# A change to a kernel

A Trainium2 kernel in raw Bass. Each change is traced through the code before it is run; then its result is given, and at the end why.

## The kernel

This version passes the check below. Parts that the changes do not touch are left out, as marked.

~~~python
from contextlib import ExitStack
import numpy as np
import concourse.bass as bass
from concourse import mybir
F32 = mybir.dt.float32
F16 = mybir.dt.float16
BF16 = mybir.dt.bfloat16
I32 = mybir.dt.int32
ALU = mybir.AluOpType
ACT = mybir.ActivationFunctionType
AX = mybir.AxisListType
P = 128
B, T, D = 4, 1024, 128
H, DH = 16, 8
TOK = B * T
NT = TOK // P
TT = T // P
HEADS = B * H
CH = 512
NCH = TOK // CH
LN_EPS = 1e-5
# ... lines 22 to 26 left out
MAX_PARTS = 2
PROD = SPLIT * SPLIT * DH
ONES_ROW = 96
RING = 4
# ... lines 31 to 37 left out
FW = 5 * F0 + D
class Chain:
    def __init__(self, eng, sem, base=0):
        self.eng, self.sem, self.n = eng, sem, base
    def __call__(self, ins):
        ins.then_inc(self.sem, 1)
        self.n = self.n + 1
        self.eng.wait_ge(self.sem, self.n)
class Mem:
    def __init__(self, nc, ctx, tag):
        self.nc, self.ctx, self.tag, self.sems = nc, ctx, tag, []
    def sb(self, name, shape, dt=F32):
        return self.ctx.enter_context(self.nc.sbuf_tensor(f"{self.tag}_{name}", shape, dt))
    def ps(self, name, shape, dt=F32):
        return self.ctx.enter_context(self.nc.psum_tensor(f"{self.tag}_{name}", shape, dt))
    def sem(self, name):
        self.sems.append(self.ctx.enter_context(self.nc.semaphore(f"{self.tag}_{name}")))
        return self.sems[-1]
    def clear_sems(self):
        nums = sorted(s.num for s in self.sems)
        starts = [n for n in nums if n - 1 not in nums]
        ends = [n + 1 for n in nums if n + 1 not in nums]
        with self.nc.Block() as block:
            @block.gpsimd
# ... lines 62 to 189 stand in the diff
    link(nc.vector.tensor_tensor(eq[:], score[:], top[:].unsqueeze(2).broadcast_to([P, NT, n]), ALU.is_equal))
    link(nc.vector.tensor_tensor(pref[:], eq[:], rank[:].unsqueeze(1).broadcast_to([P, NT, n]), ALU.mult))
    link(nc.vector.tensor_reduce(eq[:, :, 0], pref[:], AX.X, ALU.max))
    link(nc.vector.tensor_tensor(onehot[:], pref[:], eq[:, :, 0:1].broadcast_to([P, NT, n]), ALU.is_equal))
def load_ffn0(m, w, sem):
    wr = m.sb("wr", [P, E0])
    br = m.sb("br", [P, E0])
# ... lines 197 to 201 left out
    def load(eng):
        eng.dma_start(wr[:], w["Wr"]).then_inc(sem, 16)
        eng.dma_start(br[:], w["br"].unsqueeze(0).broadcast_to([P, E0])).then_inc(sem, 16)
# ... lines 205 to 207 left out
    return (wr, br, pick), consts, load
# ... lines 209 to 215 left out
FFN1_LOADS = 16 * 2
class Start:
    def __init__(self, m, nc, pairs, V, stacks, f0w, be1, be2, pick, x_parts, x_tiles, loads):
        self.nc, self.pick, self.be1, self.be2 = nc, pick, be1, be2
        self.x_parts, self.x_tiles, self.loads = x_parts, x_tiles, loads
# ... lines 221 to 228 left out
        self.bias = kf[0:64, n1:n1 + nb].rearrange("p (e f) -> p e f", e=E0)
        self.bias_high = q.bitcast(F16)[0:64, 4 * n1:4 * n1 + nb].rearrange("p (e f) -> p e f", e=E0)
        self.biases = f0w[:].rearrange("p (e f) -> p e f", e=E0)[:, :, 4 * F0:]
        self.x_in = [m.sem(f"x_in{c}") for c in range(NCH)]
        self.raw_in = [m.sem(f"raw_in{i}") for i in range(len(pairs))]
        self.high_done, self.low_done, self.bias_in, self.zeroed, self.bias_done, self.picked, self.bias_low = (
            m.sem(x) for x in ("w_high", "w_low", "bias_in", "b_zeroed", "b_high", "picked", "b_low"))
    def load(self, sp):
        def rows(c):
            sp.dma_start(self.x_tiles[c], self.x_parts[c]).then_inc(self.x_in[c], 16)
# ... lines 239 to 247 left out
        for i, (home, src, _, _) in enumerate(self.pairs):
            sp.dma_start(home, src).then_inc(self.raw_in[i], 16)
        for p in (0, 32):
            sp.dma_start(self.bias[p:p + 1, :, 0:F0], self.be1.unsqueeze(0)).then_inc(self.bias_in, 16)
            sp.dma_start(self.bias[p:p + 1, :, F0:], self.be2.unsqueeze(0)).then_inc(self.bias_in, 16)
# ... lines 253 to 260 left out
    def high(self, act, i):
        home, _, high, _ = self.pairs[i]
        act.wait_ge(self.raw_in[i], 16)
        self.nc.scalar.activation(high, home, ACT.Copy, scale=WSCALE).then_inc(self.high_done, 1)
# ... lines 265 to 270 left out
    def low(self, dve, i):
        home, _, high, low = self.pairs[i]
        dve.wait_ge(self.high_done, i + 1)
        self.nc.vector.scalar_tensor_tensor(low, home, WSCALE, high, ALU.mult, ALU.subtract).then_inc(self.low_done, 1)
# ... lines 275 to 279 left out
def route_experts(nc, tag, X, XNT, ident, rank, w, weights_in, consts, f0w, rows_d, y_d, tab, sent, returned, n,
                  start=None, ident_in=None):
    G = 8
    GT = NT // G
    wr, br, pick, tri, base, first, steps, numbers = (*w, *consts)
    R, S, W = 12, len(returned), 6
    with ExitStack() as ctx:
        m = Mem(nc, ctx, tag)
        stats = m.sb("stats", [P, NT, 6])
        mv = m.sb("mv", [P, NT, 2])
        rs = m.sb("rs", [P, NT])
        t1 = m.sb("t1", [P, NT])
        rstd = m.sb("rstd", [P, NT])
        ve = m.sb("ve", [P, NT])
        rec = m.sb("rec", [P, NT, REC])
        pad = m.sb("pad", [P, PADS, REC])
        score = m.sb("score", [P, NT, E0])
# ... lines 297 to 309 left out
        shift = m.sb("shift", [P, SLOTS0, E0])
# ... lines 311 to 313 left out
        pt = m.ps("pt", [P, 4, CH])
        psr = m.ps("psr", [P, 2, GT, P])
        pos = m.ps("pos", [P, 2, GT, P])
        stats_done, mv_done, ve_ready, ln_var, rs_ready = (m.sem(x) for x in ("stats", "mvs", "ve", "lnv", "rsr"))
        chain, xn_ready, turned, evacuated, rstd_ready = (m.sem(x) for x in ("chain", "xnr", "turned", "evac", "rstdr"))
        routed, choice, chosen, counted, hit, placed = (
            m.sem(x) for x in ("routed", "choice", "chosen", "counted", "hit", "placed"))
# ... lines 321 to 331 left out
        psy = psr[:].rearrange("p b t n -> p b (t n)")
        loaded = [m.sem(f"loaded{r}") for r in range(R)]
        rows_turned, xh_done, xl_done, slot_in, h_done, hid_done, high_done, low_done, y_done, y_out = (
            m.sem(x) for x in ("rturned", "xh", "xl", "slotin", "h", "hid", "high", "low", "y", "yout"))
        stages = range(SLOTS0 + 3)
        def inside(j):
            return 0 <= j < SLOTS0
# ... lines 339 to 437 left out
                def low(j):
                    dve.wait_ge(high_done, j + 1)
                    dve.wait_ge(hid_done, j + 1)
                    if j >= 3:
                        dve.wait_ge(y_done, j - 2)
                    nc.vector.tensor_tensor(hidl[:, j % 3, :], hid[:, j % 2, :], hidh[:, j % 3, :], ALU.subtract)\
                        .then_inc(low_done, 1)
# ... lines 445 to 511 left out
                def evacuate(c):
                    act.wait_ge(turned, c + 1)
                    nc.scalar.activation(XNT[:, c * CH:(c + 1) * CH], pt[:, c % 4, :], ACT.Copy).then_inc(evacuated, 1)
                def normalise(g):
                    act.wait_ge(away_ready, g + 1)
                    for k in range(g * GT, (g + 1) * GT):
                        nc.scalar.activation(rec[:, k, 0:D], X[:, k, :], ACT.Identity, bias=away[:, k:k + 1],
                                             scale=rstd[:, k:k + 1]).then_inc(xn_ready, 1)
# ... lines 520 to 566 left out
                def turn(c):
                    if c >= 4:
                        pe.wait_ge(evacuated, c - 3)
                    pe.wait_ge(xn_ready, 4 * c + 4)
                    for q in range(4):
                        last = nc.tensor.transpose(pt[:, c % 4, q * P:(q + 1) * P], rec[:, 4 * c + q, 0:D], ident[:])
                    last.then_inc(turned, 1)
                def route(c):
                    pe.wait_ge(evacuated, c + 1)
                    if c >= 2:
                        pe.wait_ge(choice, 5 * (c - 2) + 1)
                    for k in range(4 * c, 4 * c + 4):
                        q = (k - 4 * c) * E0
                        last = nc.tensor.matmul(psr[:, c % 2, 0, q:q + E0], XNT[:, k * P:(k + 1) * P], wr[:], start=True, stop=True)
                    last.then_inc(routed, 1)
# ... lines 582 to 652 left out
def ffn1(nc, tag, X, spare, split, score, ident, rank, w, parts, weights_in, out=None):
# ... lines 654 to 660 left out
        XH, XL = split
# ... lines 662 to 680 left out
        psy = m.ps("psy", [P, 2, CH])
        chain, e2, saved, widened, gate_ready, turned = (
            m.sem(x) for x in ("chain", "e2", "saved", "widened", "gate", "turned"))
        g_done, u_done, silu_done, su_done, hid_done, high_done, low_done, y_done, added = (
            m.sem(x) for x in ("gd", "ud", "silu", "sud", "hidd", "high", "low", "yd", "added"))
# ... lines 686 to 706 left out
                def _(sp):
                    for c in range(NCH):
                        sp.wait_ge(added, 4 * c + 4)
                        sp.dma_start(out[:, 4 * c:4 * c + 4, :], X[:, 4 * c:4 * c + 4, :]).then_inc(saved, 16)
                    sp.wait_ge(saved, 16 * NCH)
# ... lines 712 to 720 left out
                def low(c, p, k):
                    pool.wait_ge(high_done, KT1 * c + k + 1)
                    nc.gpsimd.tensor_tensor(hidl[p][:, k, :], hid[:, k % 4, :], hidh[p][:, k, :], ALU.subtract)\
                        .then_inc(low_done, 1)
# ... lines 725 to 736 left out
                def turn(c, p):
                    pe.wait_ge(widened, c + 1)
                    if not known(c, 2):
                        pe.wait_ge(hid_done, KT1 * (c - 1))
                    for q in range(4):
                        last = nc.tensor.transpose(psm[:, p, q * P:(q + 1) * P],
                                                   wide[:, p, q].rearrange("p e i -> p (e i)"), ident[:])
                    last.then_inc(turned, 1)
# ... lines 745 to 839 left out
                def weigh(c, p, k):
                    s = KT1 * c + k
                    if k == 0:
                        dve.wait_ge(turned, c + 1)
                    dve.wait_ge(su_done, s + 1)
                    if not known(s, 3):
                        dve.wait_ge(low_done, s - 2)
                    nc.vector.tensor_tensor(hid[:, k % 4, :], psm[:, p, :], su[k], ALU.mult)\
                        .then_inc(hid_done, 1)
                def add(c, q):
                    dve.wait_ge(y_done, 4 * c + q + 1)
                    nc.vector.scalar_tensor_tensor(X[:, 4 * c + q, :], psy[:, q % 2, 0:D], 1.0 / WSCALE,
                                                   X[:, 4 * c + q, :], ALU.mult, ALU.add).then_inc(added, 1)
# ... lines 853 to 872 left out
    wqT, wkT, wvT, woT = (m.sb(f"w{n}T{int(biased)}", [P, D]) for n in "qkvo")
    bq, bv, bo, lw, lb = (m.sb(n, [P, 2 if n == "bq" else D]) if biased else None
                          for n in ("bq", "bv", "bo", "lw", "lb"))
# ... lines 876 to 884 left out
ATTENTION_LOADS = (16 * 4, 16 * 10)
def norm_project(nc, tag, X, XNT, V, qd, kd, ident, w, weights_in, biased, ones, cleared, stack_loads, paired=False,
                 incoming=None, constants=None, sharpness=None, add_to_x=False, clears=None):
    wqT, wkT, wvT, bq, bv = w[:5]
    XR = 3
    with ExitStack() as ctx:
        m = Mem(nc, ctx, tag)
        stats = m.sb("stats", [P, NT, 6])
        mv = m.sb("mv", [P, NT, 2])
        ve, rs, t1, rstd, offset = (m.sb(n, [P, NT]) for n in ("ve", "rs", "t1", "rstd", "offset"))
        xn = m.sb("xn", [P, XR, 4, D])
# ... lines 896 to 898 left out
        pt = m.ps("pt", [P, 2, CH])
        psq = m.ps("psq", [P, 4, CH])
        psv = m.ps("psv", [P, 2, 4, D])
        summed, stats_done, mv_done, ve_ready, ln_var, rs_ready, newton, scaled = (
            m.sem(x) for x in ("summed", "stats", "mvs", "ve", "lnv", "rsr", "newton", "scaled"))
        xn_ready, turned, evacuated, x_added = (m.sem(x) for x in ("xnr", "turned", "evac", "xadd"))
        q_done, hi_done, rest_done, mid_done, lo_done = (m.sem(x) for x in ("qd", "hi", "rest", "mid", "lo"))
        stored = [m.sem(f"stored{r}") for r in range(4)]
        came = [m.sem(f"came{c}") for c in range(NCH)]
        v_done, v_out, ones_set = m.sem("vd"), m.sem("vo"), m.sem("ones")
        beta_in, beta_chain = m.sem("betain"), m.sem("betachain")
        loads = ATTENTION_LOADS[biased]
# ... lines 911 to 913 left out
        steps = range(-1, NCH + 2)
        def stores(i):
            return 32 if paired and i % 2 == 0 else 16
        def tiles(c):
            return slice(4 * c, 4 * c + 4)
        with nc.Block() as block:
# ... lines 920 to 968 left out
                def low(i):
                    pool.wait_ge(mid_done, i + 1)
                    nc.gpsimd.tensor_tensor(parts[:, i % 4, 2, :], rest[:, i % 4, :], parts[:, i % 4, 1, :],
                                            ALU.subtract).then_inc(lo_done, 1)
                def add(c):
                    pool.wait_ge(xn_ready, 4 * c + 4)
                    nc.gpsimd.tensor_tensor(X[:, tiles(c), :], X[:, tiles(c), :], xn[:, c % XR], ALU.add)\
                        .then_inc(x_added, 1)
# ... lines 977 to 983 left out
            def _(pe):
# ... lines 985 to 995 left out
                def turn(c):
                    pe.wait_ge(xn_ready, 4 * c + 4)
                    if c >= 2:
                        pe.wait_ge(evacuated, c - 1)
                    for q in range(4):
                        last = nc.tensor.transpose(pt[:, c % 2, q * P:(q + 1) * P], xn[:, c % XR, q, :], ident[:])
                    last.then_inc(turned, 1)
                def values(c):
                    if c >= 2:
                        pe.wait_ge(v_out, 4 * (c - 1))
                    for q in range(4):
                        last = nc.tensor.matmul(psv[:, c % 2, q, :], XNT[:, (4 * c + q) * P:(4 * c + q + 1) * P],
# ... lines 1008 to 1019 left out
            def _(act):
                nc.scalar.preload_act_table_set("natural_log_exp_and_others")
                act.wait_ge(weights_in, loads)
                def root(c):
                    act.wait_ge(ve_ready, c + 1)
                    nc.scalar.activation(rs[:, tiles(c)], ve[:, tiles(c)], ACT.Ln).then_inc(ln_var, 1)
                    act.wait_ge(ln_var, c + 1)
                    nc.scalar.activation(rs[:, tiles(c)], rs[:, tiles(c)], ACT.Exp, scale=-0.5).then_inc(rs_ready, 1)
                def normalise(c):
                    act.wait_ge(scaled, c + 1)
                    if c >= XR:
                        act.wait_ge(turned, c - XR + 1)
                        if add_to_x:
                            act.wait_ge(x_added, c - XR + 1)
                    for q in range(4):
                        k = 4 * c + q
                        nc.scalar.activation(xn[:, c % XR, q, :], X[:, k, :], ACT.Identity, bias=offset[:, k:k + 1],
                                             scale=rstd[:, k:k + 1]).then_inc(xn_ready, 1)
                def evacuate(c):
                    act.wait_ge(turned, c + 1)
                    nc.scalar.activation(XNT[:, c * CH:(c + 1) * CH], pt[:, c % 2, :], ACT.Copy).then_inc(evacuated, 1)
                def high(i):
# ... lines 1042 to 1044 left out
                    nc.scalar.activation(parts[:, i % 4, 0, :], psq[:, i % 4, :], ACT.Identity,
                                         bias=bq[:, i % 2:i % 2 + 1] if biased else 0.0).then_inc(hi_done, 1)
# ... lines 1047 to 1064 left out
            def _(dve):
                nc.vector.memset(V[:, :, :, DH:DH + 1], ones).then_inc(ones_set, 1)
                dve.wait_ge(weights_in, loads)
                def statistics(c):
                    if incoming is not None:
                        dve.wait_ge(came[c], 16)
                        nc.vector.tensor_tensor(X[:, tiles(c), :], X[:, tiles(c), :],
                                                XNT[:, c * CH:(c + 1) * CH].rearrange("p (k d) -> p k d", d=D), ALU.add)\
                            .then_inc(summed, 1)
                        dve.wait_ge(summed, c + 1)
                    for k in range(4 * c, 4 * c + 4):
                        nc.vector.bn_stats(stats[:, k, :], X[:, k, :]).then_inc(stats_done, 1)
                    for k in range(4 * c, 4 * c + 4):
                        dve.wait_ge(stats_done, k + 1)
                        nc.vector.bn_aggr(mv[:, k, :], stats[:, k, :]).then_inc(mv_done, 1)
                    dve.wait_ge(mv_done, 4 * c + 4)
                    nc.vector.tensor_scalar(ve[:, tiles(c)], mv[:, tiles(c), 1], LN_EPS, None, ALU.add)\
                        .then_inc(ve_ready, 1)
                def scale(c):
                    t = tiles(c)
                    dve.wait_ge(ve_ready, c + 1)
                    dve.wait_ge(rs_ready, c + 1)
                    link = Chain(dve, newton, 3 * c)
                    link(nc.vector.tensor_tensor(t1[:, t], rs[:, t], rs[:, t], ALU.mult))
                    link(nc.vector.scalar_tensor_tensor(t1[:, t], t1[:, t], -0.5, ve[:, t], ALU.mult, ALU.mult))
                    link(nc.vector.scalar_tensor_tensor(rstd[:, t], t1[:, t], 1.5, rs[:, t], ALU.add, ALU.mult))
                    nc.vector.scalar_tensor_tensor(offset[:, t], mv[:, t, 0], -1.0, rstd[:, t], ALU.mult, ALU.mult)\
                        .then_inc(scaled, 1)
                def rest_of(i):
# ... lines 1094 to 1096 left out
                    nc.vector.scalar_tensor_tensor(rest[:, i % 4, :], psq[:, i % 4, :],
                                                   bq[:, i % 2:i % 2 + 1] if biased else 0.0,
                                                   parts[:, i % 4, 0, :], ALU.add, ALU.subtract).then_inc(rest_done, 1)
                def values(c):
                    dve.wait_ge(v_done, c + 1)
                    for q in range(4):
                        b, t = c // 2, (4 * c + q) % TT
                        out = V[:, b * H:(b + 1) * H, t, 0:DH]
                        src = psv[:, c % 2, q, :].rearrange("p (h d) -> p h d", d=DH)
                        if biased:
                            nc.vector.tensor_tensor(out, src, bv[:].rearrange("p (h d) -> p h d", d=DH), ALU.add)\
                                .then_inc(v_out, 1)
                        else:
                            nc.vector.tensor_copy(out, src).then_inc(v_out, 1)
                for k in steps:
                    if k + 1 < NCH:
                        statistics(k + 1)
                    if 0 <= k - 2:
                        rest_of(2 * (k - 2))
                        rest_of(2 * (k - 2) + 1)
                    if k + 1 < NCH:
                        scale(k + 1)
# ... lines 1119 to 1149 stand in the diff
                    for q in range(4):
                        last = nc.tensor.transpose(ptr[:, c % 2, q * P:(q + 1) * P], F[4 * c + q], ident[:])
                    last.then_inc(turned, 1)
                turn(0)
                for c in range(NCH):
                    if c + 1 < NCH:
                        turn(c + 1)
                    pe.wait_ge(copied, c + 1)
                    if c >= 2:
                        pe.wait_ge(added, c - 1)
                    for q in range(4):
                        last = nc.tensor.matmul(psy[:, c % 2, q, :], fT[:, c % 2, q * P:(q + 1) * P], woT[:],
                                                start=True, stop=True)
# ... lines 1163 to 1249 stand in the diff
        return lambda eng: eng.dma_start(Q[i * SPLIT * DH:(i + 1) * SPLIT * DH, :], qd[:, g]).then_inc(sem, 16)
    def keys(i):
        return lambda eng: eng.dma_start(K[i * SPLIT * DH:(i + 1) * SPLIT * DH, :],
                                         kd[i, g].unsqueeze(0).broadcast_to([SPLIT, DH, T])).then_inc(sem, 16)
    return [one(i) for i in range(SPLIT) for one in (queries, keys)]
STACK_DMAS = 2 * SPLIT
def clear_stacks(eng, Qs, Ks, sem):
# ... lines 1257 to 1263 left out
def pair_transfers(Q, K, u, qd, kd, g, sem):
# ... lines 1265 to 1268 left out
    def keys(i):
        n = SPLIT - i
        return lambda eng: eng.dma_start(K[first[i]:first[i] + n * DH, :],
                                         kd[i, g].unsqueeze(0).broadcast_to([n, DH, T])).then_inc(sem, 16)
# ... lines 1273 to 1278 left out
def attend_causal(nc, tag, V, F, qd, kd, ident, stacks, loaded, steps, units, stack_in):
    SLOTS = HEADS // 2
    UNROLL = RING
    LT = 2
# ... lines 1283 to 1288 left out
    WEIGHTS = []
# ... lines 1290 to 1294 left out
    done = [1 + max(y for y, w in enumerate(WEIGHTS) if w[0] == n) for n in range(TT)]
    last_of = [max(n for n, t in enumerate(ORDER) if first(t, g) < STRIPS) for g in range(2)]
    WEIGHED = [5, 6, 9, 10, 11, NP + 1, NP + 2, NP + 3]
    with ExitStack() as ctx:
        m = Mem(nc, ctx, tag)
        Q, K = ([stack[:, RING + r, :] for r in range(RING)] for stack in stacks)
        Vh = m.sb("Vh", [P, 2, 2, TT, 32])
        mx = m.sb("mx", [P, 2, 2, 2, TT])
        rows = m.sb("rows", [2 * TT, MAX_PARTS, P], BF16)
        pt = [m.sb(f"pt{r}", [P, 2, 2, CH]) for r in range(4)]
# ... lines 1305 to 1308 left out
        ptr = m.ps("ptr", [P, CH])
        vh_cleared = m.sem("vhc")
        rows_in = [m.sem(f"rowsin{r}") for r in range(RING)]
        max_mm, max_red, joined, rows_turned, rows_sb, chain = (
# ... lines 1313 to 1556 left out
def attend_both(nc, tag, V, F, par, qd, kd, ident, stacks, scratch, stack_in):
    SLOTS = HEADS * TT // 2
    PER = TT // 2
    UNROLL = PER * RING
    LS, LT, LE, LP = 5, 7, 7, 8
# ... lines 1562 to 1565 left out
    with ExitStack() as ctx:
        m = Mem(nc, ctx, tag)
        Q, K = ([stack[:, r, :] for r in range(RING)] for stack in stacks)
# ... lines 1569 to 1571 left out
        rows = m.sb("rows", [TT, MAX_PARTS, P], BF16)
        pt = [m.sb(f"pt{r}", [P, 2, T]) for r in range(4)]
# ... lines 1574 to 1583 left out
        ptr = m.ps("ptr", [P, CH])
# ... lines 1585 to 1587 left out
        max_mm, max_red, rows_turned, rows_sb, chain = (
            m.sem(x) for x in ("maxmm", "maxred", "rturned", "rsb", "chain"))
# ... lines 1590 to 1859 left out
def program(nc, x, out, w, stop=99):
    x_v = x.rearrange("b (t p) d -> p (b t) d", p=P)
    out_v = out.rearrange("b (t p) d -> p (b t) d", p=P)
# ... lines 1863 to 1865 left out
    y_d = nc.dram_tensor("expert_rows", (TOK + PADS * P, D), F32, kind="Internal").ap()
    with ExitStack() as ctx:
        m = Mem(nc, ctx, "all")
        X = m.sb("X", [P, NT, D])
        XNT = m.sb("XNT", [P, TOK])
        V = m.sb("V", [P, HEADS, TT, DH + 1])
        ident = m.sb("ident", [P, P])
# ... lines 1873 to 1890 left out
        f0_in, a0_in, f1_in, a1_in = (m.sem(n) for n in ("f0_in", "a0_in", "f1_in", "a1_in"))
        f0, f0_consts, load_f0 = load_ffn0(m, layer["f0_"], f0_in)
        a0, load_a0 = load_attention(m, layer["a0_"], a0_in, False)
        f1, load_f1 = load_ffn1(m, layer["f1_"], f1_in, rank1, w["rank"])
        a1, load_a1 = load_attention(m, layer["a1_"], a1_in, True)
        def load_consts(eng):
            eng.dma_start(ident[:], w["ident"]).then_inc(loaded, 16)
            eng.dma_start(rank0[:], w["rank"][:, E1 - E0:]).then_inc(loaded, 16)
        chunk = [slice(c * CH // P, (c + 1) * CH // P) for c in range(NCH)]
        begin = Start(m, nc, raw, V, stacks, f0w, layer["f0_"]["be1"], layer["f0_"]["be2"], f0[2],
                      [x_v[:, c, :] for c in chunk], [X[:, c, :] for c in chunk],
                      ((load_consts,), (load_f0,), (load_a0, load_f1, load_a1)))
        F = XNT[:].rearrange("p (t h d) -> p t h d", h=HEADS, t=TT)
        tiles = [XNT[:, (k % TT) * HEADS * DH + (k // TT) * D:][:, 0:D] for k in range(NT)]
        paired = [tiles[k // TT * TT + strip_at(k % TT)] for k in range(NT)]
# ... lines 1906 to 1909 left out
        def attention_first():
            with ExitStack() as inner:
                above, units = ([inner.enter_context(nc.sbuf_tensor(f"{n}{i}", [P, P], BF16)) for i in range(2)]
                                for n in ("above", "unit"))
                def load_masks(eng):
                    for i in range(2):
                        for u in range(2):
                            there, here = slice(HALF * u, HALF * (u + 1)), slice(HALF * i, HALF * (i + 1))
                            eng.dma_start(above[i][there, :], w["mask_nm"][here, :]).then_inc(masks_in, 16)
                            eng.dma_start(units[i][there, :], w["unit"][here, :]).then_inc(masks_in, 16)
                norm_project(nc, "p2", X, XNT, V, qd, kd, ident, a0, a0_in, False, 1.0, cleared, first_pair,
                             paired=True, incoming=y_d, constants=load_masks, clears=stacks)
                attend_causal(nc, "a2", V, F, qd, kd, ident, stacks, masks_in, above, units, pair_in)
# ... lines 1923 to 1947 stand in the diff
def kernel(**inputs):
    import numpy as _np
    import ml_dtypes as _ml
    import concourse.bacc as _bacc
    from concourse import mybir as _mybir
    from concourse.bass_utils import run_bass_kernel_spmd as _run
    i = {k: _np.asarray(v) for k, v in inputs.items()}
# ... lines 1955 to 1958 left out
    arrays["f0_We2P"] = c(i["L0_ffn_We2"].reshape(E0, FT0, P, D).transpose(2, 0, 1, 3).reshape(P, E0 * F0))
# ... lines 1960 to 1991 left out
~~~

## The check

Each version is built for the chip and then run in the instruction-level simulator with its race detector on. The run must end, and the outputs must be finite and agree with the reference within bounds. A version can fail by a data race, a semaphore race, a deadlock, NaN or inf, wrong values, a read of memory that it has not written, or a refusal by the build. The simulator fills memory that was never written with NaN and refuses most reads of bytes that still belong to an earlier tile.

## Change 1, to the kernel above

~~~diff
--- before.py
+++ after.py
@@ -62,128 +62,212 @@
             def _(pool):
                 for a, b in zip(starts, ends):
                     self.nc.gpsimd.sem_clear(range(a, b))
-def ln_transposed(nc, tag, X, XNT, ident, split=None, router=None, incoming=None):
-    G = 4
-    GT = NT // G
+def norm_split(nc, tag, X, XNT, ident, split, router, incoming=None, front=None):
+    XH, XL = split
+    wr, router_in, router_loads, score = router
+    XR, YR = 3, 4
     with ExitStack() as ctx:
         m = Mem(nc, ctx, tag)
         stats = m.sb("stats", [P, NT, 6])
         mv = m.sb("mv", [P, NT, 2])
-        rs = m.sb("rs", [P, NT])
-        t1 = m.sb("t1", [P, NT])
-        rstd = m.sb("rstd", [P, NT])
-        ve = m.sb("ve", [P, NT])
-        xn = m.sb("xn", [P, NT, P])
-        pt = m.ps("pt", [P, 4, CH])
-        stats_done, mv_done, ve_ready, ln_var, rs_ready = (m.sem(x) for x in ("stats", "mvs", "ve", "lnv", "rsr"))
-        dve_chain, xn_ready, turned, evacuated = (m.sem(x) for x in ("chain", "xnr", "turned", "evac"))
-        x_added, high_done, low_done = (m.sem(x) for x in ("xadd", "high", "low"))
-        rstd_ready, summed = m.sem("rstdr"), m.sem("summed")
-        came = [m.sem(f"came{g}") for g in range(NCH)]
-        if router:
-            wr, router_in, router_loads, score = router
-            psr = m.ps("psr", score.shape)
-        routed, scored = m.sem("routed"), m.sem("scored")
+        ve, rs, t1, rstd, offset = (m.sb(n, [P, NT]) for n in ("ve", "rs", "t1", "rstd", "offset"))
+        xn = m.sb("xn", [P, XR, 4, D])
+        pt = m.ps("pt", [P, 2, CH])
+        psr = m.ps("psr", score.shape)
+        summed, stats_done, mv_done, ve_ready, ln_var, rs_ready, newton, scaled = (
+            m.sem(x) for x in ("summed", "stats", "mvs", "ve", "lnv", "rsr", "newton", "scaled"))
+        xn_ready, turned, high_done, evacuated, low_done, routed, scored = (
+            m.sem(x) for x in ("xnr", "turned", "high", "evac", "low", "routed", "scored"))
+        came = [m.sem(f"came{c}") for c in range(NCH)]
+        if front:
+            F, w, weights_in = front
+            woT, bo, lw, lb = w[5:]
+            loads = ATTENTION_LOADS[True]
+            fT = m.sb("fT", [P, 2, CH])
+            y = m.sb("y", [P, YR, 4, D])
+            ystats = m.sb("ystats", [P, NT, 6])
+            ymv = m.sb("ymv", [P, NT, 2])
+            yve, yrs, yt, yrstd, yoffset = (m.sb(n, [P, NT]) for n in ("yve", "yrs", "yt", "yrstd", "yoffset"))
+            ptr = m.ps("ptr", [P, 2, CH])
+            psy = m.ps("psy", [P, 2, 4, D])
+        f_turned, f_copied, y_done, y_in, ystats_done, ymv_done, yve_ready, yln_var, yrs_ready, ynewton, yscaled = (
+            m.sem(x) for x in ("fturned", "fcopied", "yd", "yin", "yst", "ymvs", "yve", "ylnv", "yrsr", "ynewton", "yscaled"))
+        y_normed, lb_added, weighted = (m.sem(x) for x in ("ynormed", "lbadded", "weighted"))
+        steps = range(0 if front else 2, NCH + 6)
+        def tiles(c):
+            return slice(4 * c, 4 * c + 4)
+        def inside(c):
+            return 0 <= c < NCH
         with nc.Block() as block:
             if incoming is not None:
                 @block.sync
                 def _(sp):
-                    for g in range(NCH):
-                        sp.dma_start(xn[:, g * 4:(g + 1) * 4, :],
-                                     incoming[g * CH:(g + 1) * CH, :].rearrange("(k p) d -> p k d", p=P))\
-                            .then_inc(came[g], 16)
+                    for c in range(NCH):
+                        sp.dma_start(XNT[:, c * CH:(c + 1) * CH].rearrange("p (k d) -> p k d", d=D),
+                                     incoming[c * CH:(c + 1) * CH, :].rearrange("(k p) d -> p k d", p=P))\
+                            .then_inc(came[c], 16)
             @block.vector
             def _(dve):
-                def statistics(g):
+                def statistics(c, src, st, st_done, agg, agg_done, var, var_ready):
+                    for q in range(4):
+                        nc.vector.bn_stats(st[:, 4 * c + q, :], src[:, q, :]).then_inc(st_done, 1)
+                    for q in range(4):
+                        dve.wait_ge(st_done, 4 * c + q + 1)
+                        nc.vector.bn_aggr(agg[:, 4 * c + q, :], st[:, 4 * c + q, :]).then_inc(agg_done, 1)
+                    dve.wait_ge(agg_done, 4 * c + 4)
+                    nc.vector.tensor_scalar(var[:, tiles(c)], agg[:, tiles(c), 1], LN_EPS, None, ALU.add)\
+                        .then_inc(var_ready, 1)
+                def scale(c, var_ready, root_ready, steps_done, root, t, var, inverse, agg, shift, done):
+                    k = tiles(c)
+                    dve.wait_ge(var_ready, c + 1)
+                    dve.wait_ge(root_ready, c + 1)
+                    link = Chain(dve, steps_done, 3 * c)
+                    link(nc.vector.tensor_tensor(t[:, k], root[:, k], root[:, k], ALU.mult))
+                    link(nc.vector.scalar_tensor_tensor(t[:, k], t[:, k], -0.5, var[:, k], ALU.mult, ALU.mult))
+                    link(nc.vector.scalar_tensor_tensor(inverse[:, k], t[:, k], 1.5, root[:, k], ALU.add, ALU.mult))
+                    nc.vector.scalar_tensor_tensor(shift[:, k], agg[:, k, 0], -1.0, inverse[:, k], ALU.mult, ALU.mult)\
+                        .then_inc(done, 1)
+                def attended(c):
+                    dve.wait_ge(y_done, c + 1)
+                    nc.vector.tensor_tensor(y[:, c % YR], psy[:, c % 2], bo[:].unsqueeze(1).broadcast_to([P, 4, D]),
+                                            ALU.add).then_inc(y_in, 1)
+                    dve.wait_ge(y_in, c + 1)
+                    statistics(c, y[:, c % YR], ystats, ystats_done, ymv, ymv_done, yve, yve_ready)
+                def rows(c):
+                    if front:
+                        dve.wait_ge(lb_added, c + 1)
+                        dve.wait_ge(weighted, c + 1)
+                        nc.vector.tensor_tensor(X[:, tiles(c), :], X[:, tiles(c), :], y[:, c % YR], ALU.add)\
+                            .then_inc(summed, 1)
+                        dve.wait_ge(summed, c + 1)
                     if incoming is not None:
-                        for c in range(g * GT // 4, (g + 1) * GT // 4):
-                            t = slice(4 * c, 4 * c + 4)
-                            dve.wait_ge(came[c], 16)
-                            nc.vector.tensor_tensor(X[:, t, :], X[:, t, :], xn[:, t, :], ALU.add).then_inc(summed, 1)
-                        dve.wait_ge(summed, (g + 1) * GT // 4)
-                    for k in range(g * GT, (g + 1) * GT):
-                        nc.vector.bn_stats(stats[:, k, :], X[:, k, :]).then_inc(stats_done, 1)
-                    for k in range(g * GT, (g + 1) * GT):
-                        dve.wait_ge(stats_done, k + 1)
-                        nc.vector.bn_aggr(mv[:, k, :], stats[:, k, :]).then_inc(mv_done, 1)
-                    tiles = slice(g * GT, (g + 1) * GT)
-                    dve.wait_ge(mv_done, (g + 1) * GT)
-                    nc.vector.tensor_scalar(ve[:, tiles], mv[:, tiles, 1], LN_EPS, None, ALU.add).then_inc(ve_ready, 1)
-                def normalise(g):
-                    tiles = slice(g * GT, (g + 1) * GT)
-                    dve.wait_ge(ve_ready, g + 1)
-                    dve.wait_ge(rs_ready, g + 1)
-                    link = Chain(dve, dve_chain, 3 * g)
-                    link(nc.vector.tensor_tensor(t1[:, tiles], rs[:, tiles], rs[:, tiles], ALU.mult))
-                    link(nc.vector.tensor_tensor(t1[:, tiles], t1[:, tiles], ve[:, tiles], ALU.mult))
-                    link(nc.vector.tensor_scalar(t1[:, tiles], t1[:, tiles], -0.5, 1.5, ALU.mult, ALU.add))
-                    nc.vector.tensor_tensor(rstd[:, tiles], rs[:, tiles], t1[:, tiles], ALU.mult)\
-                        .then_inc(rstd_ready, 1)
-                    dve.wait_ge(rstd_ready, g + 1)
-                    for k in range(g * GT, (g + 1) * GT):
-                        nc.vector.tensor_scalar(xn[:, k, :], X[:, k, :], mv[:, k, 0:1], rstd[:, k:k + 1],
-                                                ALU.subtract, ALU.mult).then_inc(xn_ready, 1)
-                statistics(0)
-                for g in range(1, G):
-                    statistics(g)
-                    normalise(g - 1)
-                normalise(G - 1)
-            XH, XL = split or (None, None)
+                        dve.wait_ge(came[c], 16)
+                        nc.vector.tensor_tensor(X[:, tiles(c), :], X[:, tiles(c), :],
+                                                XNT[:, c * CH:(c + 1) * CH].rearrange("p (k d) -> p k d", d=D), ALU.add)\
+                            .then_inc(summed, 1)
+                        dve.wait_ge(summed, c + 1)
+                    statistics(c, X[:, tiles(c), :], stats, stats_done, mv, mv_done, ve, ve_ready)
+                if front:
+                    dve.wait_ge(weights_in, loads)
+                for s in steps:
+                    if front and inside(s - 1):
+                        attended(s - 1)
+                    if inside(s - 3):
+                        rows(s - 3)
+                    if front and inside(s - 1):
+                        scale(s - 1, yve_ready, yrs_ready, ynewton, yrs, yt, yve, yrstd, ymv, yoffset, yscaled)
+                    if inside(s - 3):
+                        scale(s - 3, ve_ready, rs_ready, newton, rs, t1, ve, rstd, mv, offset, scaled)
             @block.gpsimd
             def _(pool):
+                def weigh(c):
+                    pool.wait_ge(y_normed, 4 * c + 4)
+                    nc.gpsimd.tensor_tensor(y[:, c % YR], y[:, c % YR], lw[:].unsqueeze(1).broadcast_to([P, 4, D]),
+                                            ALU.mult).then_inc(weighted, 1)
                 def low(c):
                     cols = slice(c * CH, (c + 1) * CH)
                     pool.wait_ge(evacuated, c + 1)
                     pool.wait_ge(high_done, c + 1)
                     nc.gpsimd.tensor_tensor(XL[:, cols], XNT[:, cols], XH[:, cols], ALU.subtract).then_inc(low_done, 1)
-                if split:
+                if front:
+                    pool.wait_ge(weights_in, loads)
                     for c in range(NCH):
-                        low(c)
+                        nc.gpsimd.tensor_tensor(X[:, tiles(c), :], X[:, tiles(c), :],
+                                                lb[:].unsqueeze(1).broadcast_to([P, 4, D]), ALU.add).then_inc(lb_added, 1)
+                for s in steps:
+                    if front and inside(s - 2):
+                        weigh(s - 2)
+                    if inside(s - 5):
+                        low(s - 5)
             @block.scalar
             def _(act):
                 nc.scalar.preload_act_table_set("natural_log_exp_and_others")
+                def copy_in(c):
+                    act.wait_ge(f_turned, c + 1)
+                    if c >= 2:
+                        act.wait_ge(y_done, c - 1)
+                    nc.scalar.activation(fT[:, c % 2, :], ptr[:, c % 2, :], ACT.Copy).then_inc(f_copied, 1)
+                def root(c, var_ready, var, out, logged, ready):
+                    act.wait_ge(var_ready, c + 1)
+                    nc.scalar.activation(out[:, tiles(c)], var[:, tiles(c)], ACT.Ln).then_inc(logged, 1)
+                    act.wait_ge(logged, c + 1)
+                    nc.scalar.activation(out[:, tiles(c)], out[:, tiles(c)], ACT.Exp, scale=-0.5).then_inc(ready, 1)
+                def normalise_y(c):
+                    act.wait_ge(yscaled, c + 1)
+                    for q in range(4):
+                        k = 4 * c + q
+                        nc.scalar.activation(y[:, c % YR, q, :], y[:, c % YR, q, :], ACT.Identity,
+                                             bias=yoffset[:, k:k + 1], scale=yrstd[:, k:k + 1]).then_inc(y_normed, 1)
+                def normalise(c):
+                    act.wait_ge(scaled, c + 1)
+                    if c >= XR:
+                        act.wait_ge(turned, c - XR + 1)
+                    for q in range(4):
+                        k = 4 * c + q
+                        nc.scalar.activation(xn[:, c % XR, q, :], X[:, k, :], ACT.Identity, bias=offset[:, k:k + 1],
+                                             scale=rstd[:, k:k + 1]).then_inc(xn_ready, 1)
                 def evacuate(c):
+                    cols = slice(c * CH, (c + 1) * CH)
                     act.wait_ge(turned, c + 1)
-                    if split:
-                        nc.scalar.activation(XH[:, c * CH:(c + 1) * CH], pt[:, c % 4, :], ACT.Copy)\
-                            .then_inc(high_done, 1)
-                    nc.scalar.activation(XNT[:, c * CH:(c + 1) * CH], pt[:, c % 4, :], ACT.Copy).then_inc(evacuated, 1)
-                for g in range(G):
-                    tiles = slice(g * GT, (g + 1) * GT)
-                    act.wait_ge(ve_ready, g + 1)
-                    nc.scalar.activation(rs[:, tiles], ve[:, tiles], ACT.Ln).then_inc(ln_var, 1)
-                    act.wait_ge(ln_var, g + 1)
-                    nc.scalar.activation(rs[:, tiles], rs[:, tiles], ACT.Exp, scale=-0.5).then_inc(rs_ready, 1)
-                    if g >= 2:
-                        for c in range((g - 2) * NCH // G, (g - 1) * NCH // G):
-                            evacuate(c)
-                for c in range((G - 2) * NCH // G, NCH):
-                    evacuate(c)
-                if router:
-                    act.wait_ge(routed, 1)
-                    nc.scalar.activation(score[:], psr[:], ACT.Copy).then_inc(scored, 1)
+                    nc.scalar.activation(XH[:, cols], pt[:, c % 2, :], ACT.Copy).then_inc(high_done, 1)
+                    nc.scalar.activation(XNT[:, cols], pt[:, c % 2, :], ACT.Copy).then_inc(evacuated, 1)
+                for s in steps:
+                    if front and inside(s - 2):
+                        normalise_y(s - 2)
+                    if inside(s - 4):
+                        normalise(s - 4)
+                    if front and inside(s):
+                        copy_in(s)
+                    if front and inside(s - 1):
+                        root(s - 1, yve_ready, yve, yrs, yln_var, yrs_ready)
+                    if inside(s - 3):
+                        root(s - 3, ve_ready, ve, rs, ln_var, rs_ready)
+                    if inside(s - 5):
+                        evacuate(s - 5)
+                act.wait_ge(routed, 1)
+                nc.scalar.activation(score[:], psr[:], ACT.Copy).then_inc(scored, 1)
             @block.tensor
             def _(pe):
+                def turn_in(c):
+                    if c >= 2:
+                        pe.wait_ge(f_copied, c - 1)
+                    for q in range(4):
+                        last = nc.tensor.transpose(ptr[:, c % 2, q * P:(q + 1) * P], F[4 * c + q], ident[:])
+                    last.then_inc(f_turned, 1)
+                def project(c):
+                    pe.wait_ge(f_copied, c + 1)
+                    if c >= 2:
+                        pe.wait_ge(y_in, c - 1)
+                    for q in range(4):
+                        last = nc.tensor.matmul(psy[:, c % 2, q, :], fT[:, c % 2, q * P:(q + 1) * P], woT[:],
+                                                start=True, stop=True)
+                    last.then_inc(y_done, 1)
+                def turn(c):
+                    pe.wait_ge(xn_ready, 4 * c + 4)
+                    if c >= 2:
+                        pe.wait_ge(evacuated, c - 1)
+                    for q in range(4):
+                        last = nc.tensor.transpose(pt[:, c % 2, q * P:(q + 1) * P], xn[:, c % XR, q, :], ident[:])
+                    last.then_inc(turned, 1)
                 def route(c):
                     pe.wait_ge(evacuated, c + 1)
                     for k in range(4 * c, 4 * c + 4):
                         last = nc.tensor.matmul(psr[:, k, :], XNT[:, k * P:(k + 1) * P], wr[:], start=True, stop=True)
                     if c == NCH - 1:
                         last.then_inc(routed, 1)
-                if router:
-                    pe.wait_ge(router_in, router_loads)
-                for c in range(NCH):
-                    if c >= 4:
-                        pe.wait_ge(evacuated, c - 3)
-                    pe.wait_ge(xn_ready, 4 * c + 4)
-                    for q in range(4):
-                        last = nc.tensor.transpose(pt[:, c % 4, q * P:(q + 1) * P], xn[:, 4 * c + q, :], ident[:])
-                    last.then_inc(turned, 1)
-                    if router and c >= 2:
-                        route(c - 2)
-                if router:
-                    route(NCH - 2)
-                    route(NCH - 1)
+                pe.wait_ge(router_in, router_loads)
+                if front:
+                    pe.wait_ge(weights_in, loads)
+                for s in steps:
+                    if front and inside(s - 1):
+                        project(s - 1)
+                    if front and inside(s):
+                        turn_in(s)
+                    if inside(s - 5):
+                        turn(s - 5)
+                    if inside(s - 6):
+                        route(s - 6)
+                route(NCH - 1)
         m.clear_sems()
 def first_argmax(link, nc, onehot, score, top, pref, eq, rank, n):
     link(nc.vector.tensor_reduce(top[:], score[:], AX.X, ALU.max))
@@ -1119,31 +1203,18 @@
                     if 0 <= k - 2:
                         values(k - 2)
         m.clear_sems()
-def project_out(nc, tag, X, F, ident, w, weights_in, normed):
-    G = 4
-    GT = NT // G
-    woT, bo, lw, lb = w[5:]
+def project_out(nc, tag, X, F, ident, w, weights_in):
+    woT = w[5]
     with ExitStack() as ctx:
         m = Mem(nc, ctx, tag)
         fT = m.sb("fT", [P, 2, CH])
-        y = m.sb("y", [P, NT, D])
-        stats = m.sb("stats", [P, NT, 6])
-        mv = m.sb("mv", [P, NT, 2])
-        ve = m.sb("ve", [P, NT])
-        rs = m.sb("rs", [P, NT])
-        t1 = m.sb("t1", [P, NT])
-        rstd = m.sb("rstd", [P, NT])
         ptr = m.ps("ptr", [P, 2, CH])
         psy = m.ps("psy", [P, 2, 4, D])
-        turned, copied, y_done, added, chain, ve_ready, ln_var, rs_ready = (
-            m.sem(x) for x in ("turned", "copied", "yd", "added", "chain", "ve", "lnv", "rsr"))
-        stats_done, mv_done, centred, weighted, lb_added, x_added = (
-            m.sem(x) for x in ("st", "ag", "centred", "weighted", "lbadded", "xadded"))
-        loads = ATTENTION_LOADS[normed]
+        turned, copied, y_done, added = (m.sem(x) for x in ("turned", "copied", "yd", "added"))
         with nc.Block() as block:
             @block.tensor
             def _(pe):
-                pe.wait_ge(weights_in, loads)
+                pe.wait_ge(weights_in, ATTENTION_LOADS[False])
                 def turn(c):
                     if c >= 2:
                         pe.wait_ge(copied, c - 1)
@@ -1163,87 +1234,17 @@
                     last.then_inc(y_done, 1)
             @block.scalar
             def _(act):
-                def copy(c):
+                for c in range(NCH):
                     act.wait_ge(turned, c + 1)
                     if c >= 2:
                         act.wait_ge(y_done, c - 1)
                     nc.scalar.activation(fT[:, c % 2, :], ptr[:, c % 2, :], ACT.Copy).then_inc(copied, 1)
-                for c in range(NCH):
-                    copy(c)
-                for g in range(G if normed else 0):
-                    tiles = slice(g * GT, (g + 1) * GT)
-                    act.wait_ge(ve_ready, g + 1)
-                    nc.scalar.activation(rs[:, tiles], ve[:, tiles], ACT.Ln).then_inc(ln_var, 1)
-                    act.wait_ge(ln_var, g + 1)
-                    nc.scalar.activation(rs[:, tiles], rs[:, tiles], ACT.Exp, scale=-0.5).then_inc(rs_ready, 1)
-            if normed:
-                @block.gpsimd
-                def _(pool):
-                    pool.wait_ge(weights_in, loads)
-                    for g in range(G):
-                        tiles = slice(g * GT, (g + 1) * GT)
-                        nc.gpsimd.tensor_tensor(X[:, tiles, :], X[:, tiles, :],
-                                                lb[:].unsqueeze(1).broadcast_to([P, GT, D]), ALU.add)\
-                            .then_inc(lb_added, 1)
-                        pool.wait_ge(centred, (g + 1) * GT)
-                        nc.gpsimd.tensor_tensor(y[:, tiles, :], y[:, tiles, :],
-                                                lw[:].unsqueeze(1).broadcast_to([P, GT, D]), ALU.mult)\
-                            .then_inc(weighted, 1)
             @block.vector
             def _(dve):
-                dve.wait_ge(weights_in, loads)
-                def add(c):
+                for c in range(NCH):
                     dve.wait_ge(y_done, c + 1)
                     tiles = slice(4 * c, 4 * c + 4)
-                    if normed:
-                        nc.vector.tensor_tensor(y[:, tiles, :], psy[:, c % 2],
-                                                bo[:].unsqueeze(1).broadcast_to([P, 4, D]), ALU.add).then_inc(added, 1)
-                    else:
-                        nc.vector.tensor_tensor(X[:, tiles, :], psy[:, c % 2], X[:, tiles, :], ALU.add)\
-                            .then_inc(added, 1)
-                def statistics(g):
-                    for k in range(g * GT, (g + 1) * GT):
-                        dve.wait_ge(added, k // 4 + 1)
-                        nc.vector.bn_stats(stats[:, k, :], y[:, k, :]).then_inc(stats_done, 1)
-                    for k in range(g * GT, (g + 1) * GT):
-                        dve.wait_ge(stats_done, k + 1)
-                        nc.vector.bn_aggr(mv[:, k, :], stats[:, k, :]).then_inc(mv_done, 1)
-                    tiles = slice(g * GT, (g + 1) * GT)
-                    dve.wait_ge(mv_done, (g + 1) * GT)
-                    nc.vector.tensor_scalar(ve[:, tiles], mv[:, tiles, 1], LN_EPS, None, ALU.add).then_inc(ve_ready, 1)
-                def centre(g):
-                    tiles = slice(g * GT, (g + 1) * GT)
-                    dve.wait_ge(ve_ready, g + 1)
-                    dve.wait_ge(rs_ready, g + 1)
-                    link = Chain(dve, chain, 4 * g)
-                    link(nc.vector.tensor_tensor(t1[:, tiles], rs[:, tiles], rs[:, tiles], ALU.mult))
-                    link(nc.vector.tensor_tensor(t1[:, tiles], t1[:, tiles], ve[:, tiles], ALU.mult))
-                    link(nc.vector.tensor_scalar(t1[:, tiles], t1[:, tiles], -0.5, 1.5, ALU.mult, ALU.add))
-                    link(nc.vector.tensor_tensor(rstd[:, tiles], rs[:, tiles], t1[:, tiles], ALU.mult))
-                    for k in range(g * GT, (g + 1) * GT):
-                        nc.vector.tensor_scalar(y[:, k, :], y[:, k, :], mv[:, k, 0:1], rstd[:, k:k + 1],
-                                                ALU.subtract, ALU.mult).then_inc(centred, 1)
-                def add_normed(g):
-                    tiles = slice(g * GT, (g + 1) * GT)
-                    dve.wait_ge(lb_added, g + 1)
-                    dve.wait_ge(weighted, g + 1)
-                    nc.vector.tensor_tensor(X[:, tiles, :], X[:, tiles, :], y[:, tiles, :], ALU.add)\
-                        .then_inc(x_added, 1)
-                if not normed:
-                    for c in range(NCH):
-                        add(c)
-                    return
-                for g in range(G):
-                    for c in range(g * GT // 4, (g + 1) * GT // 4):
-                        add(c)
-                    statistics(g)
-                    if g:
-                        centre(g - 1)
-                    if g > 1:
-                        add_normed(g - 2)
-                centre(G - 1)
-                add_normed(G - 2)
-                add_normed(G - 1)
+                    nc.vector.tensor_tensor(X[:, tiles, :], psy[:, c % 2], X[:, tiles, :], ALU.add).then_inc(added, 1)
         m.clear_sems()
 def stack_transfers(Q, K, qd, kd, g, sem):
     def queries(i):
@@ -1923,25 +1924,24 @@
         def ffn_first(n):
             route_experts(nc, f"e{n}", X, XNT, ident, rank0, f0, f0_in, f0_consts, f0w, rows_d, y_d, tab, sent,
                           returned, n, *((begin, loaded) if n == 0 else ()))
-        def ffn_second(tag, out=None, incoming=None):
+        def ffn_second(tag, out=None, incoming=None, front=None):
             with ExitStack() as inner:
                 split = [inner.enter_context(nc.sbuf_tensor(f"{tag}_{n}", [P, TOK], F16)) for n in ("XH", "XL")]
                 score = inner.enter_context(nc.sbuf_tensor(f"{tag}_score", [P, NT, E1], F32))
-                ln_transposed(nc, f"n{tag}", X, XNT, ident, split=split, router=(f1[0], f1_in, FFN1_LOADS, score),
-                              incoming=incoming)
+                turned = XNT if front is None else V[:].rearrange("p h t d -> p (h t d)")[:, 0:TOK]
+                norm_split(nc, f"n{tag}", X, turned, ident, split, (f1[0], f1_in, FFN1_LOADS, score), incoming, front)
                 spare = (XNT, V[:].rearrange("p h t d -> p (h t d)"))
                 ffn1(nc, f"f{tag}", X, spare, split, score, ident, rank1, f1, f1_parts, f1_in, out)
         steps = [
             lambda: ffn_first(0),
             attention_first,
-            lambda: project_out(nc, "o2", X, paired, ident, a0, a0_in, False),
+            lambda: project_out(nc, "o2", X, paired, ident, a0, a0_in),
             lambda: ffn_first(1),
             lambda: ffn_second("4", incoming=y_d),
             lambda: norm_project(nc, "p5", X, XNT, V, qd, kd, ident, a1, a1_in, True, 2.0, cleared, first_heads,
                                  sharpness=(par, layer["a1_"]["beta"], layer["a1_"]["t"]), add_to_x=True),
             lambda: attend_both(nc, "a5", V, F, par, qd, kd, ident, stacks, f0w, head_in),
-            lambda: project_out(nc, "o5", X, tiles, ident, a1, a1_in, True),
-            lambda: ffn_second("6", out_v),
+            lambda: ffn_second("6", out_v, front=(tiles, a1, a1_in)),
         ]
         for step in (steps[:stop] if isinstance(stop, int) else [steps[i] for i in stop]):
             step()
~~~

### Trace

1. Hunks in order.
 - Hunk 1 replaces `ln_transposed` with `norm_split`. It has `xn` [P,3,4,D], `pt` two banks, `psr` of score's shape, and with `front` also `fT`, `y` [P,4,4,D], `ptr`, `psy` and a second set of statistics. The vector, gpsimd, scalar and tensor bodies become stage loops over `steps`.
 - Hunks 2 and 3 reduce `project_out` to the plain path: `fT`, `ptr`, `psy` and four semaphores.
 - Hunk 4 passes `front=(tiles, a1, a1_in)` to the last step, gives `V` flat as the transposed target there, and drops the separate "o5" call.

2. Sizes. `V` holds 64*8*9 = 4608 fp32 per partition, so `[:, 0:TOK]` (4096) fits, and the merge of h, t, d is contiguous. PSUM: `pt` 2 banks, `ptr` 2, `psy` 2*4*128*4 = 4096 bytes = 2 banks, plus `psr` of 32*E1*4 bytes. E1 is not printed; any E1 up to 32 fits the remaining two. SBUF in the front form: 6144 (`xn`) + 8192 (`y`) + 4096 (`fT`) + two times 1664 of statistics = 21760 bytes, against 17920 before. The growth is 3840 bytes and the total cannot be formed.

3. Does the new target overwrite live data? With `front`, `F` is `tiles`, slices of the real `XNT`, while `evacuate` writes `V`. So `turn_in(c)` of late chunks still reads untouched attention output. `V` was last used in `attend_both`, an earlier block. Without `front`, chunk c of `XNT` takes the DMA of `incoming`, `rows(c)` waits `came[c]` for 16 and reads it, and `evacuate(c)` writes it only after `turned`, which follows `xn_ready`, `scaled` and the DVE's wait on `summed`. That path is ordered.

4. Ring `y`, depth 4. `attended(c)` runs at DVE step c+1; `rows(c-4)` ran at step c-1 and, after its addition of `y`, passed `dve.wait_ge(summed, c + 1)` for its own index. Chunk 4 reuses slot 0 at step 5, after `rows(0)` at step 3, which itself waited `weighted` >= 1 and thus the ACT and Pool passes over slot 0. No hazard remains on `y`.

5. Rings `fT`, `ptr`, `psy`. `turn_in(2)` waits `f_copied` 1; `copy_in(2)` waits `y_done` 1; `project(2)` waits `y_in` 1. Each names the previous user of its slot, and bank c%2 is therefore quiet when reused. Ring `xn`: `normalise(3)` waits `turned` 1, and `turn(2)` waits `evacuated` 1, which comes after the `XH` copy on the same ACT queue of strict FIFO. A middle trip, c = 5, gives 3, 4 and 4 in the same pattern.

6. Can the stages deadlock? At step s, PE does `project(s-1)` (needs `copy_in(s-1)`, ACT step s-1), then `turn_in(s)`. ACT then does `copy_in(s)` and `root(s-1)`, which needs DVE `attended(s-1)` of step s. `rows(s-3)` needs `weigh(s-3)`, Pool step s-1, fed by `normalise_y(s-3)`, ACT step s-1. `turn(s-5)` needs `normalise(s-5)` from ACT step s-1, and `evacuate(s-5)` is last at ACT step s. All dependencies point to an earlier step or to an earlier stage of the same one, so no cycle appears.

7. Newton chain. `Chain(dve, steps_done, 3 * c)` with three links ends chunk 0 at 3, chunk 1 at 6, chunk 7 at 24. The two chains use `ynewton` and `newton`. The final `shift` op reads `inverse` after the third link's wait. The algebra t = -0.5*rs²*ve, plus 1.5, times rs, matches the old form. `offset` = -mean*rstd gives the same normalisation. Affine: `X += lb` and then `+ y*lw` is the old sum; `lb_added` guards it.

8. Loop ends. NCH = 4096/512 = 8. `steps = range(0 if front else 2, NCH + 6)` ends with s = 13. In the PE body `if inside(s - 6): route(s - 6)`: first trip that acts is s = 6 with `route(0)`; s = 9 gives `route(3)`; s = 12 gives `route(6)`; s = 13 gives s-6 = 7, which is inside, so `route(7)` runs in the loop. After the loop stands `route(NCH - 1)`, which is `route(7)` a second time.

9. What does the repeat do? Inside `route(7)`, `if c == NCH - 1: last.then_inc(routed, 1)`, so the first call takes `routed` to 1 on its last matmul (k = 31). The second call begins with `pe.wait_ge(evacuated, 8)`, already met, and issues matmuls to `psr[:, 28]` to `psr[:, 31]` with `start=True`, then takes `routed` to 2.

10. Who reads `psr` meanwhile? ACT does `act.wait_ge(routed, 1)` and then `activation(score[:], psr[:], ACT.Copy)`. That wait is met by the first call. Nothing holds the second four matmuls until the copy finishes, and the copy does not wait for 2. The read covers columns 28 to 31, the very bytes being rewritten, so a PE write and an ACT read of one bank are unordered. The Trainium skill's PSUM page says that a TensorE write together with a ScalarE read on one bank and quadrant raises `PSUM_COLLISION`. The rewritten values are equal, yet the access is still a race.

11. Is it a semaphore race instead? `routed` is raised only by PE, in order, and the wait for 1 is met by one known increment. The second increment is followed by the end of the block before `clear_sems`. The fault is in the memory access. It already occurs in `ffn_second("4", ...)`, whose range also ends at 13, before the front form is reached.

12. Rest: the reduced `project_out` keeps `turned`, `copied`, `y_done`, `added` and waits `ATTENTION_LOADS[False]` on PE; the DVE reads only `psy` and `X`, so its dropped weight wait guards nothing.

13. Weighing. Rings, chains, aliasing and stage order close. The doubled `route(7)` leaves PE writes to `psr` with no order against ACT's copy on every run, and the race detector is expected to report it, in the first use of `norm_split`. A data race is forecast.

Verdict before the run: it fails with a data race (chance of passing: 4 in 100).

### Result

The version failed with a data race.

~~~text
PsumBankConflict: PSUM bank conflict (core 0): Activation READ(n4_psr) and the earlier PE WRITE(n4_psr) both use PSUM bank 2, partitions 0-31, and nothing orders them: the earlier instruction is PE instruction #6442 and engine Activation is only synchronized with PE instructions through #6438.
Prior Instruction I-13443 :  PE Matmult out=[dt.float32@n4_psr_set+248:[[256, 128], [1, 8]]] in=[dt.float32@all_wgate_set:[[8, 128], [1, 8]], dt.float32@all_XNT_set+3968:[[4096, 128], [1, 128]]] start_tensor_calc=True stop_tensor_calc=True tile_size=(128, 128) tile_position=(0, 0)  update:S[n4_routed]++1
Current Instruction I-13349 : ACT Activation wait:S[n4_routed]>=1 out=[dt.float32@4_score_set:[[256, 128], [1, 256]]] in=[dt.float32@n4_psr_set:[[256, 128], [1, 256]], 0, 1, 0] func=ActivationFunctionType.Copy  update:S[n4_scored]++1
~~~

## Trying a fix

Steps 8 to 10 found it: `n4_psr` +248 is column 31 of eight floats, PE #6442 is the last matmul of the repeated `route(7)`, four past #6438, up to which ACT's `routed` >= 1 orders PE. A repair must leave one `route(7)` per run; the loop already gives it.

~~~diff
--- before.py
+++ after.py
@@ -268,5 +268,4 @@
                     if inside(s - 6):
                         route(s - 6)
-                route(NCH - 1)
         m.clear_sems()
 def first_argmax(link, nc, onehot, score, top, pref, eq, rank, n):
~~~

The loop still runs `route(0)` to `route(7)`, s = 6 to 13, so `routed` reaches exactly 1 on the last write to `psr`, and the ACT copy follows every matmul. Offset 248 gives eight floats a column, so `psr` takes one bank and PSUM seven in the front form. No wait needed the second increment. The remaining risk is the front form, which the stop may have hidden; its rings and stage order were traced as closed. Chance of passing: 90 in 100.

The patched version passed the check.

The run confirms that with one `route(7)` the whole check passes, the form with `front` included; the patched version was not run on a chip. The patch cures the fault: the repeated matmuls are gone and no wait was added. It gives up nothing of the change. Raising the copy's wait to 2 would also order the two calls, so a repair did not have to leave one `route(7)`, as was said before the run; but it would keep four redundant matmuls.

## Why change 1 failed

A wait for at least a count orders only what comes before the increment that meets it. So, where nothing holds later matmuls until the copy finishes, the increment of `routed` that meets the copy's wait must come no earlier than the last matmul that writes `psr`.

Before the change it did. `ln_transposed` called `route(c - 2)` in a loop over `range(NCH)`, which stopped at chunk NCH - 3, and the two calls after the loop supplied the last two chunks once each. The new range covers those chunks itself.

A run on a chip could go wrong: the Trainium skill's PSUM page says a TensorE write overlapping a ScalarE read of one bank and quadrant raises `PSUM_COLLISION` and mostly spoils the read, even though the rewritten values are equal. Whether the two overlap in time there was not run.

The trace in hindsight. The forecast was right, and by the real cause. Steps 8 to 10 decided it, and they hold. As step 9 counted, the message shows four further matmuls, and, as step 11 said, the form tagged 4 is the one that fails.

Step 2 left E1 open; the printed access patterns give 8, so `psr` takes 1024 bytes, one bank. Its SBUF total rested on left-out lines. The pass of the patched version shows, in the simulator only, no fault in the rings, the stage order and the reuse of `V`, which steps 3 to 6 argued to be sound.

To carry over. When a loop is rewritten as stages with a new range, run its last trip by hand and check whether calls kept after the loop are now already made inside it, above all where a consumer waits for a fixed count of one.
